# A change to a kernel

A Trainium2 kernel in raw Bass. Each change is traced through the code before it is run; then its result is given, and at the end why.

## The inputs

From the reference program:

~~~python
kernel_name = 'mk_audio_tower_d1_tok_audfeat4096_r4_b67b80'
~~~

The reference program's inputs, by name, type and shape:

~~~text
x: float32 [32, 256, 256]
L0_tok_W_proj: float32 [1024, 1024]
L0_tok_b_proj: float32 [1024]
L0_tok_ln_g: float32 [1024]
L0_tok_ln_b: float32 [1024]
L0_tok_W_wgen: float32 [1024, 40]
L0_tok_b_wgen: float32 [40]
L0_tok_W_ff: float32 [1024, 1024]
L0_tok_b_ff: float32 [1024]
L0_attn_w_qkv: float32 [1536, 1024]
L0_attn_b_qkv: float32 [1536]
L0_attn_w_o: float32 [1024, 512]
L0_attn_b_o: float32 [1024]
L0_ffn_up: float32 [16, 64, 256]
L0_ffn_down: float32 [16, 256, 64]
L0_ffn_perm: int32 [1024]
~~~

## The kernel

This version passes the check below. Parts that the changes do not touch are left out, as marked.

~~~python
import concourse.bass as bass
from concourse import mybir
from contextlib import ExitStack
BATCH, FRAMES, CHANNELS, STRIDE = 32, 256, 256, 4
SEQ = FRAMES // STRIDE
D = CHANNELS * STRIDE
TOKENS = BATCH * SEQ
P = 128
KB = D // P
N = 512
CH = TOKENS // N
TILES = N // P
# ... lines 13 to 27 left out
def audio_tower(nc, x_t, w_proj, w_ff, w_gen, w_qkv_t, w_o_t, up, down, vecs, perm, *outs):
# ... lines 29 to 37 left out
    with ctx:
# ... lines 39 to 104 left out
        fo = [place(f"fo{i}", [P, N], F32, at)
# ... lines 106 to 149 left out
        w_ld = [sem(f"w_ld{i}") for i in range(RAW)]
        ff_used = sem("ff_used")
        w_hi = sem("w_hi")
        w_lo_v = sem("w_lo_v")
        w_lo_g = sem("w_lo_g")
# ... lines 155 to 160 left out
        ln_sum, ln_vac, ln_mean, ln_d, ln_sq, ln_var, ln_std, ln_rstd = (
            sem(s) for s in ("ln_sum", "ln_vac", "ln_mean", "ln_d", "ln_sq", "ln_var", "ln_std", "ln_rstd"))
        st_copied, mean_st, rstd_st, mean3_ok = sem("st_copied"), sem("mean_st"), sem("rstd_st"), sem("mean3_ok")
# ... lines 164 to 180 left out
        vs_ld, vs_hi, vs_lo, vs_used, o_mm, o_ev = (
            sem(s) for s in ("vs_ld", "vs_hi", "vs_lo", "vs_used", "o_mm", "o_ev"))
# ... lines 183 to 190 left out
        def since(e, s, c, per, k):
            if isinstance(c, int):
                if c * per + k > 0:
                    e.wait_ge(s, c * per + k)
            else:
                e.wait_ge(s, c * per + k)
# ... lines 197 to 204 left out
        def weight_units():
            units = []
            for half in range(2):
                for k in range(KB):
                    cols = slice(half * N, half * N + N)
                    units.append((w_proj[k * P:(k + 1) * P, cols], wp_h[:, k, cols], wp_l[:, k, cols], "v"))
            for half in range(2):
                for k in range(KB):
                    cols = slice(half * N, half * N + N)
                    units.append((w_ff[k * P:(k + 1) * P, cols], wf_h[:, k, cols], wf_l[:, k, cols],
                                  "v" if half == 0 and k < 4 else "g"))
            for k in range(KB):
                units.append((w_qkv_t[k * P:(k + 1) * P, 2 * PART:3 * PART], wv_h[:, k, :], wv_l[:, k, :], "v",
                              wv_r[:, k, :], k // 2 + 1))
            for k in range(KB):
                for col, h, l, who, r, dead in ((0, wq_h, wq_l, "g" if k < 4 else "v", wq_r, k // 2 + 1),
                                                (1, wk_h, wk_l, "v", wk_r, k + 1)):
                    units.append((w_qkv_t[k * P:(k + 1) * P, col * PART:(col + 1) * PART],
                                  h[:, k, :], l[:, k, :], who, r[:, k, :], dead))
            for half in range(2):
                for k in range(PAIRS):
                    cols = slice(half * N, half * N + N)
                    units.append((w_o_t[k * P:(k + 1) * P, cols], wo_h[:, k, cols], wo_l[:, k, cols], "g",
                                  wo_r[:, k, cols], None))
            return units
        units = weight_units()
        U_PROJ, U_FF, U_V, U_QK, U_O, U_END = 0, 16, 32, 40, 56, 64
        lo_before = [[sum(1 for u in units[:n] if u[3] == who) for n in range(len(units) + 1)] for who in "vg"]
        def one_seq(x, s):
            return x.rearrange("p (t s q) -> p s t q", s=2, q=SEQ)[:, s]
        def cv_out(n, h, s):
            return bank[cv_banks(n, h)[s]][:, 0:N // 2].rearrange("p (t q) -> p t q", q=SEQ)
        def wait_units(e, upto):
            if lo_before[0][upto]:
                e.wait_ge(w_lo_v, lo_before[0][upto])
            if lo_before[1][upto]:
                e.wait_ge(w_lo_g, lo_before[1][upto])
        def raw_load(e, u):
            src, _, _, _, raw, dead = units[u]
            if dead is None:
                e.wait_ge(v_mm, 4 * CH)
            elif dead == KB:
                e.wait_ge(ff_mm, 8 * CH)
            else:
                e.wait_ge(ff_used, dead)
            if u - RAW >= U_V:
                who = 0 if units[u - RAW][3] == "v" else 1
                e.wait_ge((w_lo_v, w_lo_g)[who], lo_before[who][u - RAW + 1])
            e.dma_start(raw, src).then_inc(w_ld[(u - U_V) % RAW], 16)
        def unit_landed(e, u):
            if u >= U_V:
                i = (u - U_V) % RAW
# ... lines 257 to 264 stand in the diff
            e.dma_start(stage[:, u % 4, :], src).then_inc(w_ld[u % 4], 16)
        def slot_count(u):
# ... lines 267 to 272 stand in the diff
            st, h, _ = unit_views(u)
            act.activation(h, st, ACT.Copy).then_inc(w_hi, 1)
        def unit_lo(e, u):
            e.wait_ge(w_hi, u + 1)
            unit_landed(e, u)
            st, h, l = unit_views(u)
            e.tensor_tensor(l, st, h.bitcast(F32), ALU.subtract)\
             .then_inc(w_lo_v if units[u][3] == "v" else w_lo_g, 1)
        def split3(pe, o, w_hl, x_hl, start, stop):
            (wh, wl), (xh, xl) = w_hl, x_hl
            pe.matmul(o, wh, xh, start=start, stop=False)
            pe.matmul(o, wh, xl, start=False, stop=False)
            return pe.matmul(o, wl, xh, start=False, stop=stop)
        def ln_sum_pool(g, L, blk):
            g.tensor_tensor(acc[:, :], blk(0), blk(1), ALU.add).then_inc(ln_sum, 1)
            for k in range(2, KB):
                since(g, ln_sum, L, 7, k - 1)
                g.tensor_tensor(acc[:, :], acc[:, :], blk(k), ALU.add).then_inc(ln_sum, 1)
        def ln_mean_pe(pe, L):
            since(pe, ln_sum, L, 7, 7)
            since(pe, ln_std, L - 1, 1, 1)
            pe.matmul(bank[LN_BANK][:, :], mean_w[:, :], acc[:, :], start=True, stop=True).then_inc(ln_mean, 1)
        def ln_center_dve(v, L, k, src, dst):
            if k == 0:
                since(v, ln_mean, L, 1, 1)
            v.tensor_tensor(dst, src, bank[LN_BANK][:, :], ALU.subtract).then_inc(ln_d, 1)
        def ln_square_act(act, L, k, d):
            since(act, ln_d, L, 8, k + 1)
            if k >= 2:
                since(act, ln_vac, L, 7, max(1, k - 2))
            act.activation(squares(L)[:, k % 2, :], d, ACT.Square).then_inc(ln_sq, 1)
        def squares(L):
            return sq0 if isinstance(L, int) and L in (CH - 1, CH) else sq
        def ln_var_add(g, L, k):
            since(g, ln_sq, L, 8, k + 1)
            if k > 1:
                since(g, ln_vac, L, 7, k - 1)
            t, at = (sq8, k) if L >= 3 * CH - 2 else (squares(L), k % 2)
            g.tensor_tensor(vacc[:, :], t[:, 0, :] if k == 1 else vacc[:, :], t[:, at, :],
                            ALU.add).then_inc(ln_vac, 1)
        def ln_var_pool(g, L):
            for k in range(1, KB):
                ln_var_add(g, L, k)
        def ln_var_pe(pe, L):
            since(pe, ln_vac, L, 7, 7)
            since(pe, ln_d, L, 8, 8)
            pe.matmul(bank[LN_BANK][:, :], mean_w[:, :], vacc[:, :], start=True, stop=True).then_inc(ln_var, 1)
        def ln_std_act(act, L, last_scale):
            since(act, ln_var, L, 1, 1)
            last_scale(act)
            act.activation(rstd[:, :], bank[LN_BANK][:, :], ACT.Sqrt, bias=eps[:, 0:1]).then_inc(ln_std, 1)
        def ln_rstd_dve(v, L):
            since(v, ln_std, L, 1, 1)
            v.reciprocal(rstd[:, :], rstd[:, :]).then_inc(ln_rstd, 1)
            since(v, ln_rstd, L, 1, 1)
        def stat_sum_pool(g, L, k, blk):
            if k > 1:
                since(g, ln_sum, L, 7, k - 1)
            g.tensor_tensor(acc[:, :], blk(0) if k == 1 else acc[:, :], blk(k), ALU.add).then_inc(ln_sum, 1)
        def stat_copy_act(act, L, S):
            since(act, mean_st, S - 1, 16, 16)
            since(act, ln_d, L - 1, 8, 8)
            since(act, ln_mean, L, 1, 1)
            act.activation(mean_t[:, :], bank[LN_BANK][:, :], ACT.Copy).then_inc(st_copied, 1)
        def stat_center(e, L, S, k, src):
            if k == 0:
                since(e, st_copied, S, 1, 1)
            if L == 3 * CH - 1:
                since(e, ln_vac, L - 1, 7, max(1, k))
            elif L < 3 * CH - 2 and k >= 2:
                since(e, ln_vac, L, 7, max(1, k - 2))
            dst = sq8[:, k, :] if L >= 3 * CH - 2 else sq[:, k % 2, :]
            e.tensor_tensor(dst, src, mean_t[:, :], ALU.subtract).then_inc(ln_d, 1)
        def stat_square_act(act, L, k):
            since(act, ln_d, L, 8, k + 1)
            d = sq8[:, k, :] if L >= 3 * CH - 2 else sq[:, k % 2, :]
            act.activation(d, d, ACT.Square).then_inc(ln_sq, 1)
        def stat_mean_pe(pe, L, b=LN_BANK):
            since(pe, ln_sum, L, 7, 7)
            pe.matmul(bank[b][:, :], mean_w[:, :], acc[:, :], start=True, stop=True).then_inc(ln_mean, 1)
        def stat_var_pe(pe, L, S, b=LN_BANK):
            since(pe, ln_vac, L, 7, 7)
            since(pe, st_copied, S, 1, 1)
            for t in range(TILES):
                mm = pe.matmul(bank[b][:, t:t + 1], vacc[:, t * P:(t + 1) * P], mean_w[:, 0:1],
                               start=True, stop=True)
            mm.then_inc(ln_var, 1)
        def row_var_pe(pe, L, b):
            since(pe, ln_vac, L, 7, 7)
            pe.matmul(bank[b][0:1, :], mean_w[:, 0:1], vacc[:, :], start=True, stop=True).then_inc(ln_var, 1)
        def stat_std_act(act, L):
            b = LN_BANK
            since(act, ln_var, L, 1, 1)
            since(act, rstd_st, L - 1, 16, 16)
            since(act, sm5, L - 1, 8, 1)
            act.activation(rstd4[:, :], bank[b][:, 0:TILES], ACT.Sqrt, bias=eps[:, 0:1]).then_inc(ln_std, 1)
        def turned(n, step):
            return 16 * (CH - 1 + 3 * n + step)
        def row_std_act(act, L, b):
            n = L - 2 * CH
            since(act, ln_var, L, 1, 1)
            act.wait_ge(rstd_st, turned(n, 0))
            act.activation(srow[:, :], bank[b][0:1, :], ACT.Sqrt, bias=eps[0:1, 0:1]).then_inc(ln_std, 1)
        def stat_recip_dve(v, L):
            if L < CH:
                since(v, ln_std, L, 1, 1)
            else:
                v.wait_ge(rstd_st, turned(L - 2 * CH, 2))
            v.reciprocal(rstd4[:, :], rstd4[:, :]).then_inc(ln_rstd, 1)
        block = ctx.enter_context(nc.Block())
        @block.sync
        def _(sp):
            for k in range(KB):
                unit_load(sp, U_PROJ + k)
                sp.dma_start(xs[:, k, :], x_t[k * P:(k + 1) * P, 0:N]).then_inc(a_ld[k], 16)
            for k in range(KB):
                unit_load(sp, U_PROJ + KB + k)
                if k == SMALL_AFTER:
                    sp.dma_start(vec[:, :], vecs).then_inc(const_ld, 16)
                    sp.dma_start(rows[:, :], perm).then_inc(const_ld, 16)
# ... lines 393 to 397 left out
            for u in range(U_FF, U_FF + 4):
                unit_load(sp, u)
# ... lines 400 to 403 left out
            def stat_store(S, i):
                if i == 0:
                    sp.wait_ge(st_copied, S + 1)
                    sp.dma_start(stat_s[S, 0:1, :], mean_t[0:1, :]).then_inc(mean_st, 16)
                else:
                    sp.wait_ge(ln_rstd, S + 1)
                    sp.dma_start(stat_s[S, 1].rearrange("(t p) -> p t", p=P), rstd4[:, :],
                                 allow_slow_non_contiguous=True).then_inc(rstd_st, 16)
            def a_store(c, g):
                sp.wait_ge(a_ev, c * KB + 4 * g + 4)
                sp.dma_start(h0_s[c, :, g * 4 * N:(g + 1) * 4 * N],
                             ho[:, 4 * g:4 * g + 4, :]).then_inc(a_st[g], 16)
            def b_load(n):
                for g in range(2):
                    sp.wait_ge(a_st[g], 16 * (n + 1))
                if n == 1:
                    sp.wait_ge(a_mm, CH * KB)
                    sp.wait_ge(cv_mm, LOAD_AFTER)
                elif n == 2:
                    sp.wait_ge(yt_mm, KB * n)
                sp.dma_start(db[n][:, :, :], h0_s[n]).then_inc(b_ld[n], 16)
                if n < CH - 1:
                    sp.wait_ge(mean_st, 16 * (n + 1))
                    sp.wait_ge(rstd_st, 16 * (n + 1))
                    if n > 0:
                        sp.wait_ge(y_scaled, KB * n)
                    sp.dma_start(mt[:, :], stat_s[n, 0].partition_broadcast(P)).then_inc(b_ld[n], 16)
                    sp.dma_start(rt[:, :], stat_s[n, 1].partition_broadcast(P)).then_inc(b_ld[n], 16)
            def band_skew(n):
                sp.wait_ge(sm5, n * 8 + 8)
                sp.wait_ge(band_zeroed, 16 * min(n + 2, CH))
                for s in range(2):
                    for tap in range(TAPS):
                        at = (s * SEQ_ROWS + tap) * LINE
                        dst = band_s[n][at:at + SEQ * (LINE + UNITS)].rearrange("(q n) -> q n", q=SEQ)[:, 0:UNITS]
                        sp.dma_start(dst, wk5[s * SEQ:(s + 1) * SEQ, tap, :]).then_inc(skewed, 16)
            def band_load(n):
                sp.wait_ge(skewed, 160 * (n + 1))
                if n == 0:
                    sp.wait_ge(band_zeroed, 16 * CH)
                elif n == 1:
                    sp.wait_ge(a_mm, CH * KB)
                else:
                    sp.wait_ge(ar_ev, n * KB)
                dst = band0 if n == 0 else band
                for s in range(2):
                    at = (s * SEQ_ROWS + TAPS - 1) * LINE
                    sp.dma_start(dst[s * SEQ:(s + 1) * SEQ, :, :],
                                 band_s[n][at:at + SEQ * LINE].rearrange("(r n) -> r n", r=SEQ))\
                      .then_inc(band_ld[n % 2], 16)
            for c in range(CH):
                if c + 1 < CH:
                    a_load(c + 1)
                    band_zero(c + 1)
                if c == CH - 1:
                    b_load(0)
                    band_load(0)
# ... lines 461 to 476 stand in the diff
                    sp.wait_ge(ff_add, 8 * c + m - 1)
                sp.dma_start(res[:, m % 2, :], h0_s[c, :, m * N:(m + 1) * N]).then_inc(res_ld[m % 2], 16)
            def ff_store(c, m):
                sp.wait_ge(ff_add, 8 * c + m + 1)
                sp.dma_start(h1_s[c, :, m * N:(m + 1) * N], fo[m % 4][:, :]).then_inc(fo_st[m % 4], 16)
            def c_load(n):
                if n == 0:
                    sp.wait_ge(yt_mm, KB * (CH - 1))
                else:
                    sp.wait_ge(xc_lo, n * KB)
                for i in range(4):
                    sp.wait_ge(fo_st[i], 16 * 2 * (n + 1))
                sp.dma_start(dc[:, :, :], h1_s[n]).then_inc(c_ld, 16)
            for c in range(CH):
                if c == 1:
                    b_load(2)
                    band_load(2)
                res_load(c, 0)
                res_load(c, 1)
                if c == 2:
                    band_skew(3)
                    band_load(3)
                for m in range(KB):
                    if c == CH - 1:
                        for u in {4: range(U_V, U_QK), 6: range(U_QK, U_QK + 2), 7: range(U_QK + 2, U_QK + 4)}.get(m, ()):
                            raw_load(sp, u)
                    ff_store(c, m)
                    if m == 5 and c == CH - 2:
                        c_load(0)
                    if m + 2 < KB:
                        res_load(c, m + 2)
            for u in range(U_QK + 4, U_O):
                raw_load(sp, u)
            c_load(1)
            def vs_load(c):
                if c == 0:
                    sp.wait_ge(xc_sc, 8 * CH)
                elif c == 1:
                    sp.wait_ge(qk_mm, 8 * CH)
                else:
                    sp.wait_ge(vs_lo, 4 * c)
                sp.wait_ge(vo_st, 16 * 4 * (c + 1))
                sp.dma_start((vs0 if c == 0 else vs)[:, :, :], vals_s[c]).then_inc(vs_ld, 16)
            def h2_load(c):
                if c == 0:
                    sp.wait_ge(qk_mm, 8 * CH)
                elif c == 1:
                    sp.wait_ge(pv_mm, PAIRS * CH)
                else:
                    sp.wait_ge(ln_d, 8 * (2 * CH + c - 1))
# ... lines 527 to 565 left out
            def d_stat_load(n):
                sp.wait_ge(mean_st, 16 * (CH + n))
# ... lines 568 to 574 left out
            for c in range(CH):
# ... lines 576 to 585 left out
                for g in range(2):
                    sp.wait_ge(o_ev, 8 * c + 4 * g + 4)
# ... lines 588 to 602 left out
        def _(g):
# ... lines 604 to 633 left out
            for u in range(U_FF + 4, U_V):
                unit_lo(g, u)
            def b_add(c, m):
                since(g, ff_ev, c, 8, m + 1)
                since(g, res_ld[m % 2], c, 64, 16 * (m // 2 + 1))
                g.tensor_tensor(fo[m % 4][:, :], fo[m % 4][:, :], res[:, m % 2, :], ALU.add).then_inc(ff_add, 1)
# ... lines 640 to 662 left out
            for u in range(U_V, U_O):
                if units[u][3] == "g":
# ... lines 665 to 674 left out
            def o_sum(c):
                for k in range(1, SUM_SPLIT if c in (0, CH - 1) else 1):
                    g.wait_ge(o_ev, 8 * c + k + 1)
# ... lines 678 to 705 left out
                    ln_var_pool(g, 2 * CH + c - 1)
                o_sum(c)
            for s in range(CH * KB + 1):
                for i, steps in enumerate(CENTERS):
                    for k in steps.get(s - 2, ()):
                        if k > 0:
                            ln_var_add(g, 3 * CH - 2 + i, k)
                if s > 0:
                    scatter((s - 1) // KB, (s - 1) % KB)
                n, k = divmod(s - GATHER_AFTER, KB)
                if 0 <= n < CH - 2:
                    gather(n + 2, [k])
        @block.scalar
        def _(act):
            def a_high(c, k):
                since(act, a_ld[k], c, 16, 16)
                released(act, c - 1, k, KB, a_used, a_mm)
                act.activation(xa_h[:, k, :], xs[:, k, :], ACT.Copy).then_inc(a_hi, 1)
            for k in range(KB):
                unit_hi(act, U_PROJ + k)
                a_high(0, k)
            for k in range(KB):
                unit_hi(act, U_PROJ + KB + k)
            def a_evac(c, ms):
                for m in ms:
                    since(act, a_st[m // 4], c, 16, 0)
                    if c > 0:
                        act.wait_ge(ln_d, 8 * (c - 1) + m + 1)
                        act.wait_ge(yr_lo, 8 * (c - 1) + m + 1)
                    act.wait_ge(a_mm, 8 * c + m + 1)
                    act.activation(ho[:, m, :], bank[m][:, :], ACT.Identity,
                                   bias=vec[:, B_PROJ + m:B_PROJ + m + 1]).then_inc(a_ev, 1)
            def y_high(n, k, src):
                since(act, yr_used, n, 8, k - 1)
                act.activation(yr_h[:, k % 2, :], src[:, k, :], ACT.Copy).then_inc(yr_hi, 1)
            def gate_logits(n):
                since(act, yr_used, n, 8, 8)
                since(act, lgt_mm, n - 1, 1, 1)
                act.activation(lg[:, :], bank[7][0:2 * LOGITS, :], ACT.Copy).then_inc(lg_ev, 1)
            def gate_exp(n):
                since(act, sm5, n, 8, 4)
                act.activation(lg5[:, :, :], lg5[:, :, :], ACT.Exp).then_inc(exp5, 1)
            def turn_evac(n, h):
                since(act, yt_mm, n, 8, h + 1)
                since(act, cv_mm, n, 8, h - 1)
                act.activation(yt[:, h % 2, :], bank[YT_BANKS[h % 2]][:, :], ACT.Copy).then_inc(yt_ev, 1)
            def conv_high(n, h):
                since(act, cv_mm, n, 8, h + 1)
                for s in range(2):
                    act.activation(one_seq(cv_h[:, h, :], s), cv_out(n, h, s), ACT.Copy).then_inc(cv_hi, 1)
# ... lines 756 to 761 stand in the diff
                since(act, y_scaled, n, 8, k + 1)
                act.activation(db[n][:, k, :], db[n][:, k, :], ACT.Identity,
                               bias=vec[:, LN_B + k:LN_B + k + 1]).then_inc(y_b, 1)
            def y_late(k):
                act.wait_ge(yr_lo, 8 * (CH - 1) + k + 1)
                act.activation(db_late[:, k, :], db_late[:, k, :], ACT.Identity, scale=vec[:, LN_G + k:LN_G + k + 1],
                               bias=vec[:, LN_B + k:LN_B + k + 1]).then_inc(y_b, 1)
            def a_stats(n):
                y_high(n, 0, ho)
                y_high(n, 1, ho)
                y_high(n, 2, ho)
                stat_copy_act(act, n, n)
                for k in range(KB):
                    stat_square_act(act, n, k)
                    if k + 3 < KB:
                        y_high(n, k + 3, ho)
            def a_step(c):
                if c > 0:
                    a_stats(c - 1)
                a_evac(c, A_GROUPS[0])
                if c == 0:
                    act.wait_ge(wg_cent, 2)
                    act.activation(wg[:, :, 0, :], wgs[:, :, :], ACT.Copy).then_inc(wg_hi, 1)
                else:
                    gate_logits(c - 1)
                    stat_std_act(act, c - 1)
                    gate_exp(c - 1)
                a_evac(c, A_GROUPS[1])
                for k in range(KB - 1 if c + 1 < CH else 0):
                    a_high(c + 1, k)
                if c == CH - 1:
                    act.wait_ge(a_lo, KB * CH)
                    for k in range(KB):
                        y_base(0, k)
                        if k % 2 == 0:
                            unit_hi(act, U_FF + k // 2)
                a_evac(c, A_GROUPS[2])
                if c + 1 < CH:
                    a_high(c + 1, KB - 1)
            act.wait_ge(const_ld, 32)
            for c in range(CH):
                a_step(c)
            for h in range(CONV_HEADS + 1):
                if h < CONV_HEADS:
                    turn_evac(0, h)
                if h > 0:
                    conv_high(0, h - 1)
            act.wait_ge(ln_mean, CH)
            act.activation(mean3[:, :], bank[MEAN_BANK][:, :], ACT.Copy).then_inc(mean3_ok, 1)
            for i in range(2):
                act.wait_ge(a_st[i], 16 * CH)
            for u in range(U_FF + 4, U_FF + 8):
                act.wait_ge(ln_d, 8 * (CH - 1) + u - U_FF - 3)
# ... lines 815 to 828 left out
            def b_step(c, ahead):
                first = c == 0
                if first:
                    for k in range(4):
                        unit_hi(act, U_FF + 8 + k)
                    act.wait_ge(ln_d, 8 * CH)
                    for k in range(4):
                        unit_hi(act, U_FF + 12 + k)
                        if k < 3:
                            y_base(1, k)
                    act.wait_ge(mean_st, 16 * (CH - 1))
                    act.wait_ge(ln_vac, 7 * (CH - 1))
# ... lines 841 to 868 left out
                if not ahead:
                    for k in range(4):
                        act.wait_ge(ff_used, 4 + k // 2 + 1)
                        unit_hi(act, U_V + k)
# ... lines 873 to 907 left out
            for u in range(U_V + 4, U_O):
# ... lines 909 to 919 left out
                    act.activation(vs_h[:, k, :], src[:, k, :], ACT.Copy).then_inc(vs_hi, 1)
            c_values(0, range(TILES))
            c_qk(0, 0)
            def c_step(c, ahead):
                later = not (isinstance(c, int) and c == 0)
                c_softmax_exp(c, 0)
                if ahead and not later:
                    c_squares(c + 1, range(5))
                if later:
                    c_vals(c - 1, PAIRS - 1)
                    c_values(c, range(TILES))
                if ahead and later:
                    c_squares(c + 1)
                c_qk(c, 1)
                c_pt(c, 0)
                if ahead and not later:
                    c_squares(c + 1, range(5, KB))
                c_softmax_exp(c, 1)
                if not ahead:
                    for u in range(U_O, U_O + 4):
                        unit_hi(act, u)
                    vs_high(0, range(PAIRS))
                if ahead:
                    c_std(c + 1)
                c_qk(c, 2)
                c_vals(c, 0)
                c_pt(c, 1)
                c_softmax_exp(c, 2)
                if ahead:
                    for k in range(KB - 1):
                        xc_high(c + 1, k)
                c_qk(c, 3)
                if ahead:
                    xc_high(c + 1, KB - 1)
                c_vals(c, 1)
                if not ahead:
                    for u in range(U_O + 4, U_END):
                        unit_hi(act, u)
                c_pt(c, 2, PT_BANK if ahead else PT_LAST)
                c_softmax_exp(c, 3)
                if ahead:
                    c_qk(c + 1, 0)
                c_vals(c, 2)
                c_pt(c, 3, PT_BANK if ahead else PT_LAST)
                if not ahead:
                    c_vals(c, 3, PV_LAST)
            chunks(act, 0, CH - 1, lambda c: c_step(c, True))
            c_step(CH - 1, False)
            for c in range(CH):
                if c > 0:
                    L = 2 * CH + c - 1
# ... lines 971 to 982 stand in the diff
                    act.wait_ge(up_mm, 4 * (b - RING) + 4)
                act.activation(dd_h[:, b % RING, :], dd[:, b % KB, :], ACT.Copy).then_inc(xd_hi, 1)
            def gelus(c, a):
                for i in range(FFB):
                    act.wait_ge(up_mm, 32 * c + 4 * a + i + 1)
                    if 8 * c + a > 1:
                        act.wait_ge(g_used, 4 * (8 * c + a - 2) + i + 1)
                    act.activation(gt[a % 2][:, i, :], bank[i][:, :], ACT.Gelu).then_inc(gelu_ok, 1)
            L = 3 * CH - 1
            for s in range(CH * KB):
                gelus(s // KB, s % KB)
                if s in UP_AT:
                    half = slice(4 * UP_AT.index(s), 4 * UP_AT.index(s) + 4)
                    act.wait_ge(up_ld, 32)
                    act.activation(up_h[:, half, :], up_f[:, half, :], ACT.Copy).then_inc(w_hi, 1)
                if SPLIT_FROM <= s + RING - 1 < CH * KB:
                    xd_high(s + RING - 1)
                for i, steps in enumerate(CENTERS):
                    for k in steps.get(s - 1, ()):
                        stat_square_act(act, L - 1 + i, k)
                if s == VAR_AT[0] + 1:
                    row_std_act(act, L - 1, FF_VAR_BANK)
                    stat_copy_act(act, L, 2 * CH - 2)
                if s == VAR_AT[1] + 1:
                    row_std_act(act, L, FF_VAR_BANK)
        @block.vector
        def _(v):
            def a_low(c, k):
                since(v, a_hi, c, 8, k + 1)
                v.tensor_tensor(xa_l[:, k, :], xs[:, k, :], xa_h[:, k, :].bitcast(F32),
                                ALU.subtract).then_inc(a_lo, 1)
            for k in range(KB):
                unit_lo(v, U_PROJ + k)
                a_low(0, k)
            for k in range(KB):
                unit_lo(v, U_PROJ + KB + k)
            v.wait_ge(wg_ok, 16)
            v.wait_ge(const_ld, 32)
            for k in range(KB):
                v.tensor_scalar(out=wgs[:, k, :], in0=wg_raw[:, k, :], scalar1=vec[:, LN_G + k:LN_G + k + 1],
                                scalar2=None, op0=ALU.mult).then_inc(wg_ok, 1)
            v.wait_ge(wg_mm, 1)
            v.tensor_tensor(ccol[0:LOGITS, :], bank[7][0:LOGITS, 64:65], vec[0:LOGITS, B_GEN:B_GEN + 1],
                            ALU.add).then_inc(wg_cent, 1)
            v.wait_ge(wg_ok, 16 + KB)
            v.tensor_tensor(wgs[:, :, :], wgs[:, :, :], bank[7][:, 0:LOGITS].unsqueeze(1).to_broadcast([P, KB, LOGITS]),
                            ALU.subtract).then_inc(wg_cent, 1)
            v.wait_ge(wg_cent, 1)
            v.wait_ge(masks_ok, 15)
            v.tensor_scalar(out=diagc[0:LOGITS, :], in0=ident[0:LOGITS, 0:LOGITS], scalar1=ccol[0:LOGITS, 0:1],
                            scalar2=None, op0=ALU.mult).then_inc(wg_cent, 1)
# ... lines 1034 to 1132 left out
            def ff_low(i):
                v.wait_ge(yt_mm, 2 * i + 2)
                unit_lo(v, U_FF + i)
# ... lines 1136 to 1144 left out
            def b_step(c):
                if c == 0:
                    v.wait_ge(mean3_ok, 1)
                    v.wait_ge(a_mm, 8 * CH)
                    for k in LATE_ORDER:
                        v.tensor_tensor(db_late[:, k, :], ho[:, k, :], mean3[:, :], ALU.subtract).then_inc(ln_d, 1)
# ... lines 1151 to 1225 left out
            for u in range(U_V, U_V + 16):
                if units[u][3] == "v":
                    unit_lo(v, u)
            for u in range(U_V + 16, U_O):
                if units[u][3] == "v":
# ... lines 1231 to 1268 left out
            def o_evac(c, ms):
                for m in ms:
                    v.wait_ge(o_ld[c % 2][m // 4], 16 * (c // 2 + 1))
                    v.wait_ge(o_mm, 8 * c + m + 1)
                    v.scalar_tensor_tensor(out=h2[c % 2][:, m, :], in0=bank[m][:, :],
                                           scalar=vec[:, B_O + m:B_O + m + 1], in1=h2[c % 2][:, m, :],
                                           op0=ALU.add, op1=ALU.add).then_inc(o_ev, 1)
            def o_sum(c, ms):
                for m in ms:
                    v.wait_ge(o_ev, 8 * c + m + 1)
# ... lines 1279 to 1301 left out
            def up_low(i):
# ... lines 1303 to 1305 left out
                v.tensor_tensor(up_l[:, half, :], up_f[:, half, :], up_h[:, half, :].bitcast(F32),
                                ALU.subtract).then_inc(w_lo_v, 1)
# ... lines 1308 to 1358 left out
        def _(pe):
# ... lines 1360 to 1449 left out
            def conv(n, h):
# ... lines 1451 to 1453 left out
                elif h == 0:
# ... lines 1455 to 1468 left out
            def ff_group(c, g, k):
# ... lines 1470 to 1472 left out
                if isinstance(c, int) and c == 0 and g < 2:
                    wait_units(pe, U_FF + KB * g + k + 1)
# ... lines 1475 to 1482 left out
            def b_step(c, ahead):
# ... lines 1484 to 1505 left out
                elif ahead:
# ... lines 1507 to 1527 left out
            def c_values(c, ts, beside=None):
                if c == 0:
                    pe.wait_ge(ff_ev, 8 * (CH - 1) + TILES)
                elif 2 in ts:
# ... lines 1532 to 1536 left out
                for k in range(KB):
                    since(pe, xc_lo, c, 8, k + 1)
                    if isinstance(c, int) and c == 0:
                        wait_units(pe, U_V + k + 1)
# ... lines 1541 to 1548 left out
            def c_qk(c, m, beside=None):
# ... lines 1550 to 1554 left out
                elif m == 0:
# ... lines 1556 to 1593 left out
                        since(pe, v_ev, c, 4, 4)
                    for u in range(TILES // 2):
                        at = j * N // 2 + u * P
                        mm = pe.transpose(bank[b][:, at:at + P], pr[:, j, u * P:(u + 1) * P], ident[:, :])
                mm.then_inc(pt_mm, 1)
            def c_mix(c, m, banks=PV_BANK):
                since(pe, pt_ev, c, 4, m + 1)
                since(pe, vo_ev, c, 8, 2 * m)
                since(pe, v_ev, c, 4, 4)
                halves = [slice(HEAD * j, HEAD * j + HEAD) for j in range(2)]
                for t in range(TILES):
                    for j in range(2):
                        col = m * P + j * HEAD
                        for s in range(2):
                            mm = pe.matmul(bank[banks[s]][halves[j], t * SEQ:(t + 1) * SEQ],
                                           vv[halves[s], t, col:col + HEAD], pt[halves[s], j, t * SEQ:(t + 1) * SEQ],
                                           start=True, stop=True)
                mm.then_inc(pv_mm, 1)
            def c_step(c, ahead):
                later = not (isinstance(c, int) and c == 0)
                if not later:
                    ln_mean_pe(pe, c + 1 + CH)
                c_scores(c, 0)
                if later:
                    c_values(c, (0, 1), lambda: c_mix(c - 1, 3))
                    c_values(c, (2, 3))
                if ahead and later:
                    ln_mean_pe(pe, c + 1 + CH)
                c_qk(c, 1)
                c_turn(c, 0)
                c_scores(c, 1)
                c_qk(c, 2, (lambda: ln_var_pe(pe, c + 1 + CH)) if ahead else None)
                c_turn(c, 1)
                c_mix(c, 0)
                c_scores(c, 2)
                c_qk(c, 3)
                c_turn(c, 2, PT_BANK if ahead else PT_LAST)
                c_mix(c, 1)
                c_scores(c, 3)
                if ahead:
                    c_qk(c + 1, 0)
                    c_turn(c, 3)
                    c_mix(c, 2)
            c_values(0, range(TILES))
            c_qk(0, 0)
            chunks(pe, 0, CH - 1, lambda c: c_step(c, True))
            c_step(CH - 1, False)
            def o_group(c, g, k):
                ms = A_GROUPS[g]
                if c == 0 and g < 2:
# ... lines 1644 to 1650 stand in the diff
                if g == 0:
                    since(pe, vs_lo, c, 4, k + 1)
                for m in ms:
                    cols = slice(m * P, (m + 1) * P)
                    mm = split3(pe, bank[m][:, :], (wo_h[:, k, cols], wo_l[:, k, cols]),
                                (vs_h[:, k, :], vs_l[:, k, :]), k == 0, k == PAIRS - 1)
                    if k == PAIRS - 1:
                        mm.then_inc(o_mm, 1)
                if g == 2 and k < PAIRS - 1:
                    mm.then_inc(vs_used, 1)
            for k in range(PAIRS):
                o_group(0, 0, k)
            c_mix(CH - 1, 2)
            c_turn(CH - 1, 3, PT_LAST)
            pe.wait_ge(vo_ev, 8 * CH - 2)
            o_group(0, 1, 0)
            o_group(0, 1, 1)
            pe.wait_ge(o_ev, PV_LAST[1] + 1)
            c_mix(CH - 1, 3, PV_LAST)
            o_group(0, 1, 2)
            o_group(0, 1, 3)
            pe.wait_ge(vo_ev, 8 * CH)
            for c in range(CH):
                for g in range(2 if c == 0 else 0, 3):
                    for k in range(PAIRS):
                        o_group(c, g, k)
# ... lines 1677 to 1684 stand in the diff
                    if 8 * c + a < SPLIT_FROM:
                        since(pe, xd_sc, c, 8, a + 1)
                    else:
                        pe.wait_ge(xd_lo, 8 * c + a - SPLIT_FROM + 1)
                        pe.wait_ge(w_lo_v, lo_before[0][U_END] + 2)
                since(pe, gelu_ok, c, 32, 4 * a + 2 * blk - 2)
                cols = slice(blk * P, (blk + 1) * P)
                halves = [slice(FF_IN * j, FF_IN * (j + 1)) for j in range(2)]
                b = (8 * c + a) % RING
                if 8 * c + a < SPLIT_FROM:
                    for j, r in enumerate(halves):
                        mm = pe.matmul(bank[2 * blk + j][:, :], up_f[r, a, cols], dd[r, a, :], start=True, stop=True)
                else:
                    for j, r in enumerate(halves):
                        pe.matmul(bank[2 * blk + j][:, :], up_h[r, a, cols], dd_h[r, b, :], start=True, stop=False)
                    for j, r in enumerate(halves):
                        pe.matmul(bank[2 * blk + j][:, :], up_h[r, a, cols], dd_l[r, a, :], start=False, stop=False)
                    for j, r in enumerate(halves):
                        mm = pe.matmul(bank[2 * blk + j][:, :], up_l[r, a, cols], dd_h[r, b, :], start=False, stop=True)
                mm.then_inc(up_mm, 2)
            def ff_down(c, a, i):
                head, blk = i % 2, i // 2
                if i == 0 and 8 * c + a > 1:
                    pe.wait_ge(d_ev, 8 * c + a - 1)
                side = slice(FF_IN * head, FF_IN * (head + 1))
                pe.wait_ge(gelu_ok, 32 * c + 4 * a + i + 1)
                pe.matmul(bank[4 + a % 2][side, :], dn_f[:, FFB * a + 2 * head + blk, :], gt[a % 2][:, i, :],
                          start=blk == 0, stop=blk == 1).then_inc(g_used, 1)
            pe.wait_ge(o_ev, 8 * (CH - 1) + 4)
            pe.wait_ge(up_ld, 32)
            pe.wait_ge(dn_ld, 64)
            for blk in range(2):
                ff_up(0, 0, blk)
            pe.wait_ge(o_ev, 8 * (CH - 1) + 6)
            for s in range(CH * KB):
                c, a = divmod(s, KB)
                if s + 1 < CH * KB:
                    for blk in range(2):
                        ff_up((s + 1) // KB, (s + 1) % KB, blk)
                for i in range(FFB):
                    ff_down(c, a, i)
                if s == VAR_AT[0]:
                    pe.wait_ge(o_ev, 8 * CH)
                for i in range(2):
                    if s == VAR_AT[i]:
                        row_var_pe(pe, 3 * CH - 2 + i, FF_VAR_BANK)
                if s == VAR_AT[0]:
                    stat_mean_pe(pe, 3 * CH - 1)
A_GROUPS = [(0, 1, 2), (3, 4, 5), (6, 7)]
YT_BANKS, CV_BANKS = (0, 2), ((3, 4), (6, 7))
SMALL_AFTER, LOAD_AFTER, FIRST_LOW = 2, 4, 6
MEAN_AFTER, MEAN_BANK = 7, 5
LATE_ORDER = (0, 2, 4, 6, 1, 3, 5, 7)
# ... lines 1738 to 1744 stand in the diff
WARM, WARM_BANK = 12, 7
RING, SPLIT_FROM, UP_AT = 4, 16, (5, 6)
RAW = 9
LOW_FIRST = 5
PREP_AFTER, GATHER_AFTER = 4, 5
def cv_banks(n, h):
    return CV_BANKS[h % 2 if n == 0 else 0]
def kernel(**inputs):
    import numpy as np
    import concourse.bacc as bacc
    from concourse.bass_utils import run_bass_kernel_spmd
    a = {k: np.asarray(v) for k, v in inputs.items()}
    def cols(v):
        return v.reshape(-1, P).T
    arrays = {
        "x_t": a["x"].reshape(TOKENS, D).T,
        "w_proj": a["L0_tok_W_proj"],
        "w_ff": a["L0_tok_W_ff"],
        "w_gen": a["L0_tok_W_wgen"],
        "w_qkv_t": a["L0_attn_w_qkv"].T,
        "w_o_t": a["L0_attn_w_o"].T,
        "up": a["L0_ffn_up"],
        "down": a["L0_ffn_down"],
        "vecs": np.concatenate([cols(a["L0_tok_b_proj"]), cols(a["L0_tok_ln_g"]), cols(a["L0_tok_ln_b"]),
                                cols(a["L0_tok_b_ff"]), cols(a["L0_attn_b_o"]), cols(a["L0_attn_b_qkv"]),
                                cols(np.pad(a["L0_tok_b_wgen"], (0, P - LOGITS)))], axis=1),
        "perm": cols(a["L0_ffn_perm"]),
    }
    nc = bacc.Bacc("TRN2", target_bir_lowering=False, num_devices=1)
    given, args = {}, []
    for name, v in arrays.items():
        v = np.ascontiguousarray(v)
        given[name] = v
        args.append(nc.dram_tensor(name, v.shape, mybir.dt.from_np(v.dtype), kind="ExternalInput").ap())
    for c in range(CH):
        args.append(nc.dram_tensor(f"out_{c}", (D, N), mybir.dt.float32, kind="ExternalOutput").ap())
    audio_tower(nc, *args)
    r = run_bass_kernel_spmd(nc, [given], core_ids=[0])
    got = np.stack([r.results[0][f"out_{c}"].T for c in range(CH)])
    return np.ascontiguousarray(got).reshape(BATCH, SEQ, D)
~~~

## The check

Each version is built for the chip and then run in the instruction-level simulator with its race detector on. The run must end, and the outputs must be finite and agree with the reference within bounds. A version can fail by a data race, a semaphore race, a deadlock, NaN or inf, wrong values, a read of memory that it has not written, or a refusal by the build. The simulator fills memory that was never written with NaN and refuses most reads of bytes that still belong to an earlier tile.

## Change 1, to the kernel above

~~~diff
--- before.py
+++ after.py
@@ -257,8 +257,14 @@
                 e.wait_ge(w_ld[i], 16 * ((u - U_V) // RAW + 1 + (U_V // 4 if i < 4 else 0)))
             else:
                 e.wait_ge(w_ld[u % 4], slot_count(u))
+        def unit_early(e, i):
+            e.wait_ge(w_ld[i], slot_count(U_FF + i))
+            e.dma_start(fo[i][:, :], units[U_FF + 4 + i][0]).then_inc(w_ld[i], 16)
         def unit_load(e, u):
-            if u >= 4:
+            if U_FF + 8 <= u < U_FF + 12:
+                e.wait_ge(w_lo_v, lo_before[0][u - 7])
+                e.wait_ge(w_ld[u % 4], slot_count(u - 4))
+            elif u >= 4:
                 who = 0 if units[u - 4][3] == "v" else 1
                 e.wait_ge((w_lo_v, w_lo_g)[who], lo_before[who][u - 3])
             src = units[u][0]
@@ -267,6 +273,8 @@
             return 16 * (u // 4 + 1)
         def unit_views(u):
             raw = units[u][4] if u >= U_V else stage[:, u % 4, :]
+            if U_FF + 4 <= u < U_FF + 8:
+                raw = fo[u - U_FF - 4][:, :]
             return raw, units[u][1], units[u][2]
         def unit_hi(act, u):
             unit_landed(act, u)
@@ -461,16 +469,20 @@
                 if c > 0:
                     stat_store(c - 1, 0)
                     stat_store(c - 1, 1)
+                    if c == CH - 1:
+                        sp.wait_ge(ln_vac, 7 * c)
+                        sp.wait_ge(ln_d, 8 * c)
+                        sp.wait_ge(mean_st, 16 * c)
+                        for i in range(4):
+                            unit_early(sp, i)
                     band_skew(c - 1)
                 a_store(c, 0)
                 a_store(c, 1)
-            for u in range(U_FF + 4, U_FF + 6):
-                unit_load(sp, u)
             b_load(1)
-            for u in range(U_FF + 6, U_FF + 10):
+            for u in range(U_FF + 8, U_FF + 12):
                 unit_load(sp, u)
             band_load(1)
-            for u in range(U_FF + 10, U_V):
+            for u in range(U_FF + 12, U_V):
                 unit_load(sp, u)
             def res_load(c, m):
                 if 8 * c + m >= 2:
@@ -756,6 +768,8 @@
             def ff_relu(c, m):
                 since(act, ff_mm, c, 8, m + 1)
                 since(act, fo_st[m % 4], c, 32, 16 * (m // 4))
+                if c == 0 and m < 4:
+                    act.wait_ge(w_lo_g, lo_before[1][U_FF + 8])
                 act.activation(fo[m % 4][:, :], bank[m][:, :], ACT.Relu,
                                bias=vec[:, B_FF + m:B_FF + m + 1]).then_inc(ff_ev, 1)
             def y_base(n, k):
@@ -971,12 +985,12 @@
                     if c == 1:
                         act.wait_ge(vo_st, 64 * CH)
                     stat_copy_act(act, L, CH + c - 2)
+                    if c > 1:
+                        row_std_act(act, L - 1, VAR_BANK)
                     for k in range(KB if c < CH - 1 else 0):
                         stat_square_act(act, L, k)
                 if c + 1 < CH:
                     vs_high(c + 1, range(PAIRS))
-                if 0 < c < CH - 1:
-                    row_std_act(act, L, VAR_BANK)
             def xd_high(b):
                 act.wait_ge(xd_sc, b + 1)
                 if b >= SPLIT_FROM + RING:
@@ -1644,7 +1658,7 @@
                     wait_units(pe, U_O + PAIRS * g + k + 1)
                 if k == 0 and c > 0:
                     pe.wait_ge(o_ev, 8 * (c - 1) + ms[-1] + 1)
-                if k == 0 and g == 1 and c > 1:
+                if k == 0 and g == 2 and c > 1:
                     pe.wait_ge(ln_std, 2 * CH + c - 1)
                 if k == 0 and g == 2 and c > 0:
                     pe.wait_ge(st_copied, CH + c - 1)
@@ -1677,8 +1691,7 @@
                         if c > 0 and (g, k) == (0, 2):
                             pe.wait_ge(o_ev, 8 * c)
                             stat_mean_pe(pe, 2 * CH + c - 1)
-                        if c > 1 and (g, k) == (0, 1):
-                            pe.wait_ge(o_ev, 8 * (c - 1) + VAR_BANK + 1)
+                        if c > 1 and (g, k) == (0, 2):
                             row_var_pe(pe, 2 * CH + c - 2, VAR_BANK)
             def ff_up(c, a, blk):
                 if blk == 0:
@@ -1738,7 +1751,7 @@
 PT_BANK, PT_LAST = 2, 6
 PV_BANK, PV_LAST = (7, 3), (7, 0)
 SUM_SPLIT = 5
-VAR_BANK = 3
+VAR_BANK = 7
 CENTERS = ({0: (0, 1), 1: (2, 3), 2: (4, 5), 3: (6, 7)},
            {8: (0, 1), 9: (2, 3), 10: (4, 5), 11: (6, 7)})
 VAR_AT, FF_VAR_BANK = (6, 14), 7
~~~

### Trace

1. The diff, hunk by hunk.
 - `unit_early` is new: it waits `w_ld[i]` and loads unit U_FF+4+i (20..23) into `fo[i]`, incrementing `w_ld[i]`. `unit_load` gets a branch for units 24..27.
 - `unit_views`: raw source for 20..23 becomes `fo[0..3]`, [P, N] F32.
 - sync: at c == CH-1, new waits and four early loads; the old loads of 20, 21 and of 22..25 are replaced by 24..27, then 28..31.
 - `ff_relu`: new wait on `w_lo_g` before the first write of `fo[m]`.
 - scalar tail: `row_std_act(L)` moves from the end of step c to step c+1, as L-1, after `stat_copy_act`.
 - `o_group`: the `ln_std` wait moves from g == 1 to g == 2.
 - tensor: `row_var_pe` moves from (0,1) to (0,2), and an `o_ev` wait goes.
 - `VAR_BANK` 3 becomes 7.

2. Constants. TOKENS = 32*64 = 2048, CH = 4, KB = 8, TILES = 4. Units: proj 0..15, ff 16..31. Units 0..15 are "v", 16..19 "v", 20..31 "g". So lo_before[0][20] = 20, lo_before[1][20] = 0, lo_before[1][24] = 4, lo_before[1][32] = 12.

3. Do the counts of `w_ld` still fit? Slot i = u % 4 and `slot_count(u)` = 16*(u//4+1). Unit 16+i expects 80, and 20+i expects 96. `unit_early` waits `w_ld[i]` >= 80, then increments to 96. Unit 24+i waits `slot_count(u - 4)` = slot_count(20+i) = 96, then goes to 112. Unit 28+i follows the ordinary branch and goes to 128. For raw units i < 4 `unit_landed` adds U_V // 4 = 8 to the count, 16*8 = 128, which agrees. No two increments of one semaphore are in flight together, since each load waits for the former. The counts close.

4. Stage reuse. Unit 24+i overwrites stage slot i, last holding unit 16+i, which is read by `unit_hi` on ScalarE and `unit_lo` on VectorE. The new branch waits `lo_before[0][u - 7]`: for u = 24, index 17, value 17, so VectorE has finished unit 16. For u = 27, index 20, value 20. `unit_lo` itself waits `w_hi` >= u+1, so the ScalarE read is complete too. Unit 28 uses the ordinary branch: units[24][3] is "g", lo_before[1][25] = 5, so GpSimd has finished unit 24 under `w_lo_g`. Closed.

5. The order of `w_hi`. `unit_hi` increments one shared count and `unit_lo` waits u+1. ScalarE order is 16..19 in `a_step(3)`, 20..23 at "for u in range(U_FF + 4, U_FF + 8)", then 24..27 and 28..31 in `b_step`. That order is unchanged and ascending.

6. Who owns the bytes of `fo`? They are placed at an address `at` by `place(f"fo{i}", [P, N], F32, at)`, so they overlay earlier tensors, and the placement is left out. The new waits hint at which: `ln_vac` >= 21 (GpSimd reads of squares for L = 0..2), `ln_d` >= 24, `mean_st` >= 48. `squares(L)` is `sq0` for L in (3, 4) and `sq` otherwise; `sq`, `vacc`, `acc`, `mean_t` are candidate areas. With `ln_vac` 21, `sq` has had its last stage-A readers for L = 0..2. Stage-A L = 3 runs in `sq0`, after `mean3`.
 The code before loaded only `stage` here; `fo` was written first by `ff_relu`. In the passing code, ScalarE waits before using `fo` include "act.wait_ge(mean_st, 16 * (CH - 1))" and "act.wait_ge(ln_vac, 7 * (CH - 1))" in the first `b_step`, beside "act.wait_ge(ln_d, 8 * CH)". So the passing code guards the first `fo` write with the same `mean_st` 48 and `ln_vac` 21. These are exactly the new values; the `ln_d` 24 is the centre step of the same L. The overlay is therefore `sq` and `mean_t`. The `mean_t` users are `stat_center` (`ln_d` 24) and the store (`mean_st` 48). Closed as far as the printed lines show.

7. Does sync deadlock at c == 3? Before the block `stat_store(2, 0)` and `stat_store(2, 1)` run: `st_copied` 3, `ln_rstd` 3. `ln_rstd` for L = 2 needs `ln_std`, hence `ln_vac` 21, hence `ln_d` 24. So both waits are already implied. `mean_st` 48 is the just-issued store. `unit_early` waits `w_ld[i]` >= 80: units 16..19 were loaded by sync ahead of this loop. Nothing waits on a later sync instruction. `band_skew(2)` follows.

8. Does the `ff_relu` wait deadlock? It needs `w_lo_g` >= lo_before[1][24] = 4, the GpSimd `unit_lo` of 20..23, which needs `w_hi` 24 and the loads. GpSimd runs "for u in range(U_FF + 4, U_V): unit_lo(g, u)" before `b_add`. ScalarE's `unit_hi` of 20..23 precedes `b_step`. The relu then writes `fo` only after both readers. Sync's units 24..27 need VectorE counts and the early loads' `w_ld` 96, and `ff_low(i)` waits `yt_mm` 2i+2, with head 0's turn work on PE from `b_load(0)`. Sync puts `b_load(1)` before unit 24: `b_load(1)` waits `a_st` 32, `a_mm` 32 and `cv_mm` 4, none needing units 20 and above. Formerly two loads preceded it. Its `mt` load for n = 1 waits `y_scaled` 8. PE conv 0 does not print a need for weight units. It closes on the printed lines.

9. Bank 7 on the tail. In step c >= 2, PE at (0,2) waits `o_ev` 8c, so banks 0..7 of c-1 are evacuated, runs `stat_mean_pe(2CH+c-1)` into LN_BANK, then `row_var_pe(2CH+c-2, 7)`. `o_mm` for g == 2 (banks 6, 7) of c comes later. The write to bank 7 is after `o_ev` 8c, which covers m = 7 of c-1. Then `o_group(c, 2, 0)` waits `ln_std` >= 2CH+c-1, which is the std of L = 2CH+c-2: for c = 2, L = 8, `ln_std` 9. Agrees. What is LN_BANK? It is hidden, but g == 2 waits `st_copied`, which puts it in (6, 7).

10. Is LN_BANK 7 or 6? If 7, `stat_mean_pe` and `row_var_pe` would share the bank, and `row_var_pe` would overwrite row 0 of the mean before ScalarE copies it; it waits only `ln_vac`, not `st_copied(CH+c-2)`. `gate_logits` reads bank 7 into `lg` while `stat_mean_pe` uses LN_BANK across stage A; `a_evac` uses all banks in groups. In stage C, `c_mix` writes PV_BANK (7, 3) between `ln_mean_pe(c+1+CH)` and `ln_std`, and PT_BANK is 2. In `c_step`, `ln_var_pe` comes before `c_mix(c, 0)`, while `ln_std` is issued by ScalarE after `c_softmax_exp(c, 1)`, with PE's `c_mix` waiting only `pt_ev`, `vo_ev`, `v_ev`. For the later c, `c_mix(c - 1, 3)` writes bank 7 before the mean. With LN_BANK 7, bank 7 would be written by `c_mix(c, 0)` with no printed wait on `ln_std`, so the passing code could not be race-free. LN_BANK is thus 6. The Trainium skill's page on PSUM forbids two engines only in the same bank and quadrant, so ScalarE reading 6 beside PE in 7 is clean.

11. ScalarE order in the tail: c = 2 issues `stat_copy_act(9)`, then `row_std_act(8, 7)`, then squares of L = 9. c = 3 issues `stat_copy_act(10)`, `row_std_act(9, 7)`. L = 8 and 9 are covered, as before (c = 1 and 2). `row_std_act` waits `ln_var` L+1 and `rstd_st` turned(n, 0) = 16*(3+3n).
 For L = 9, n = 1: 96, i.e. the previous row's three moves, which follow `ln_std` 9. No cycle is visible: the sync side is left out in part. Sync's `d_stat_load(n)` and the turning steps sit in and after the c loop, mostly in the left-out part of lines 568 to 602.

12. Is there a sync cycle? Sync at c waits `o_ev` 8c+4 and 8c+8 for h2 stores, from VectorE. Turn steps for n = 0 need `ln_std` 9, which now comes during c = 2 at (0,2) and needs `o_ev` 16. `o_ev` 20 needs `o_mm` 20, in groups 0 and 1 of c = 2, which no longer need `ln_std`. `o_ev` 24 needs group 2, gated by `ln_std` 9, whose wait is `ln_var` 9 and `rstd_st` 48, the earlier stores of S = 0..2. For n = 1, `ln_std` 10 at c = 3 needs `rstd_st` 96, so the sync turn of n = 0 must be issued ahead of anything awaiting `o_ev` past 31. The hidden placement decides, and `srow` turns before `o_ev` 32 are needed.
 `stat_copy_act(9)` precedes and needs `mean_st`, `ln_d` 72 and `ln_mean` 10. `ln_d` 72 is L = 8's centre. No printed need runs backward from `ln_std` 9.

13. `row_var_pe(L)` waits `ln_vac` 7L+7: for L = 8, 63. GpSimd's `ln_var_pool(2CH + c - 1)` at c = 1 gives L = 8, before `o_sum(c)`, needing `ln_sq` from ScalarE at c = 1. ScalarE issues those squares before `vs_high(2)`. Available. And `acc`/`vacc` reuse: the next writer of `vacc`, L = 9, could overwrite it before PE reads. `ln_var_add(g, 9, 1)` waits `ln_sq` 73, the first square of L = 9, which ScalarE issues after `row_std_act(8)`, itself after `ln_var` 9. So `vacc` is read before it is rewritten; that explains the placement before the squares. For L = 10, at FF: `ln_sq` 81 follows `row_std_act(9)` at c = 3. Closed.

14. FF phase: `row_std_act(10, FF_VAR_BANK)` is unchanged; `ff_up` writes banks 0..3 and `ff_down` 4, 5, so bank 7 is free. The mean of L = 10 at c = 3 is copied before `o_group(3, 2, 0)`.

15. Weighing. Loads into `fo` are the riskiest new access: the early DMA into overlaid bytes. The waits `ln_vac` 21 and `mean_st` 48 match the guard the first `fo` writer already used, and `w_lo_g` 4 protects the later relu. The remaining doubt is a hidden sync wait in the tail and the `fo` address. No fault follows from the printed lines; the forecast is a pass.

Verdict before the run: it passes the check (chance of passing: 77 in 100).

### Result

The version failed with a data race.

~~~text
RaceCondition: Single-core race (core 0)
WRITE(sq_75) without proper synchronization with prior op READ(sq_75) which is Pool instruction #223, but this WRITE is only synchronized with Pool instructions through #222.
Prior Instruction I-1298 :  PL TensorTensor wait:S[ln_vac]>=61 out=[dt.float32@vacc_76_set:[[512, 128], [1, 512]]] in=[dt.float32@vacc_76_set:[[512, 128], [1, 512]], dt.float32@sq_75_set:[[1024, 128], [1, 512]]] op=AluOpType.add  update:S[ln_vac]++1
Current Instruction I-5063 : DVE TensorTensor wait:S[st_copied]>=5 out=[dt.float32@sq_75_set:[[1024, 128], [1, 512]]] in=[dt.float32@h2_1_134_set:[[4096, 128], [1, 512]], dt.float32@mean_t_86_set:[[512, 128], [1, 512]]] op=AluOpType.subtract  update:S[ln_d]++1
~~~

## Trying a fix

The message's write, waiting `st_copied` >= 5, is `stat_center` of L = 9, k = 0, into `sq[:, 0, :]`. The Pool read waits `ln_vac` >= 61 = 7*8 + 5, so it is `ln_var_add` of L = 8, k = 6, on the same slot. For L = 8 and 9, `stat_center` waits on `ln_vac` only for k >= 2; VectorE's last such wait, for L = 8, k = 7, is 56 + 5 = 61, which stops one add short. Formerly `row_var_pe` of L = 8 waited `ln_vac` 63 at (0, 1), before `stat_mean_pe` of L = 9 at (0, 2), so `ln_mean` and then `st_copied` carried all seven adds. The change places `row_var_pe` behind `stat_mean_pe`. A repair must order both slots' last reads before k = 0 and 1. Extra waits in `stat_center` would do, but the old PE order also covers every other user of `ln_mean`, at c = 3 too.

~~~diff
--- before.py
+++ after.py
@@ -1691,7 +1691,7 @@
                         if c > 0 and (g, k) == (0, 2):
                             pe.wait_ge(o_ev, 8 * c)
+                            if c > 1:
+                                row_var_pe(pe, 2 * CH + c - 2, VAR_BANK)
                             stat_mean_pe(pe, 2 * CH + c - 1)
-                        if c > 1 and (g, k) == (0, 2):
-                            row_var_pe(pe, 2 * CH + c - 2, VAR_BANK)
             def ff_up(c, a, blk):
                 if blk == 0:
~~~

PE now waits `ln_vac` 63 at c = 2 and 70 at c = 3 before it issues the mean, so `st_copied` again implies every read of both `sq` slots. Bank 7 is still written after `o_ev` 8c, and no count changes. The adds waited for depend only on the preceding step, so no cycle appears. The remaining risk is a left-out line that relied on `row_std_act` preceding `stat_copy_act`, likely in the sync turning steps; that keeps the forecast below certainty. Chance of passing: 84 in 100.

The patched version passed the check.

The run confirms that putting `row_var_pe` ahead of the mean closes the race and leaves nothing else for the check to find; the patched version was not run on a chip. It cures the fault but orders more than needed: the whole mean waits for `ln_vac` 63, and at c = 3 for 70, although L = 10 centres into `sq8`. The change's mean-first order on PE is given up. The forecast's left-out sync lines were a guess.

## Why change 1 failed

The rule: a buffer may be rewritten by an engine other than its last reader only when the write is ordered after its last read, by a wait of its own or through a chain of other waits. Here that means `ln_vac` 62 for k = 0 and 63 for k = 1, from the parity `k % 2` and the seven adds per L. Before the change two paths carried it: the PE order that the try names, and ScalarE, where `row_std_act` for L = 8 ran at the end of step c = 1, ahead of `stat_copy_act` for L = 9, and waited `ln_var` 9. The change removed both, and the patch restores the one on PE. The Trainium skill's architecture overview says engines synchronize only through semaphores, so a chip could overwrite a square before it is summed.

The trace in hindsight. Steps 11 and 13 both handled the move and stopped short. Step 13 asked only about `vacc`, and closed it because `ln_sq` 73 follows `row_std_act(8)`; the conclusion holds, but the count is wrong: `since(g, ln_sq, L, 8, k + 1)` at k = 1 is 74 for L = 9, the second square, and 82, not 81, for L = 10. Step 9 checked the move on PE only for its banks and its `ln_std` count. No step asked what else the old places of `row_std_act` and `row_var_pe` had ordered, and step 13 looked only at the squares of L = 9, although the centre writes the same slots earlier.

Step 6 also overclaims: "The overlay is therefore `sq` and `mean_t`" is a guess from matching waits, with the placement unseen. Step 15's "No fault follows from the printed lines" is false: the printed `stat_center` waits for no more than `ln_vac` 61 in L = 8 and not at all for k = 0 and 1 of L = 9, and the printed path to `st_copied` 5 no longer carried the rest. It ranked that DMA as riskiest and did not weigh the moved instructions on ScalarE and PE; the patched version passed with the early loads untouched.

To carry over. When an instruction with a wait moves later past one that increments a semaphore, list every buffer whose reuse rested on that increment implying the wait, and recheck the first writes of the next round, here k = 0 and k = 1.
